# A change to a kernel

A Trainium2 kernel in raw Bass. Each change is traced through the code before it is run; then its result is given, and at the end why.

## The inputs

From the reference program:

~~~python
kernel_name = 'mk_hybrid_d1_jaxref_r8_3f8856'
~~~

The reference program's inputs, by name, type and shape:

~~~text
L0_attn_a_x: float32 [2, 1024, 128]
L0_attn_a_norm_w: float32 [128]
L0_attn_a_in_proj_w: float32 [512, 128]
L0_attn_a_conv_w: float32 [256, 1, 4]
L0_attn_a_conv_b: float32 [256]
L0_attn_a_x_proj_w: float32 [40, 256]
L0_attn_a_dt_proj_w: float32 [256, 8]
L0_attn_a_dt_proj_b: float32 [256]
L0_attn_a_A_log: float32 [256, 16]
L0_attn_a_D: float32 [256]
L0_attn_a_out_proj_w: float32 [128, 256]
L0_attn_b_norm_w: float32 [128]
L0_attn_b_in_proj_w: float32 [772, 128]
L0_attn_b_conv_w: float32 [512, 4]
L0_attn_b_conv_b: float32 [512]
L0_attn_b_dt_bias: float32 [4]
L0_attn_b_A_log: float32 [4]
L0_attn_b_D: float32 [4]
L0_attn_b_ssm_norm_w: float32 [256]
L0_attn_b_out_proj_w: float32 [128, 256]
L0_attn_b_post_norm_w: float32 [128]
L0_attn_b_gate_w: float32 [384, 128]
L0_attn_b_up_w: float32 [384, 128]
L0_attn_b_down_w: float32 [128, 384]
L0_ffn_gate_weight: float32 [8, 128]
L0_ffn_shared_gate_up: float32 [1876, 128]
L0_ffn_shared_down: float32 [128, 938]
L0_ffn_experts_gate_up: float32 [8, 1876, 128]
L0_ffn_experts_down: float32 [8, 128, 938]
~~~

## The kernel

This version passes the check below. Parts that the changes do not touch are left out, as marked.

~~~python
import itertools
from contextlib import ExitStack
import numpy as np
import concourse.bass as bass
from concourse import mybir
F32 = mybir.dt.float32
F32R = mybir.dt.float32r
I32 = mybir.dt.int32
ALU = mybir.AluOpType
ACT = mybir.ActivationFunctionType
AX = mybir.AxisListType
P = 128
BATCH, SEQ = 2, 1024
T = BATCH * SEQ
CH = 512
NCH = T // CH
# ... lines 17 to 21 left out
PADC = 4
PADDED = SEQ + PADC
EXPERTS = 8
INTER = 938
NI = 7
TAIL = INTER - NI * P
UT = 64
GU = 2 * NI * P + UT + TAIL
GW = 2 * INTER
TOP = 2
TT = T // P
TILES = NI + 1
RING = 3
SLOT_TILES = (TOP * T + EXPERTS * (P - 1)) // P
HALVES = (INTER // 2 + 1, INTER // 2 - 1)
EW = 2 * GW + 2 * TILES * P
NPRE = (NCH - 1) * TILES
# ... lines 39 to 54 left out
def cols(c):
    return slice(c * CH, (c + 1) * CH)
def load_stage(k, d):
# ... lines 58 to 65 left out
    k.ps = k.ctx.enter_context(nc.psum_tensor("ps", [P, 8, CH], F32))
# ... lines 67 to 75 left out
    k.raw_gu, k.sh_gu = k.twin("sh_gu", [P, 2, GU], k.ctx)
    k.raw_dn, k.sh_dn = k.twin("sh_dn", [P, TILES, 2, P], k.ctx)
# ... lines 78 to 81 left out
    k.gap_zero, k.shared_loaded = k.sem("gap_zero"), k.sem("shared_loaded")
    k.shared_high, k.shared_ready = k.sem("shared_high"), k.sem("shared_ready")
    consts_set = k.sem("consts_set")
    with nc.Block() as block:
        @block.sync
        def _(sp):
            for c in range(NCH):
                sp.dma_start(k.x[:, cols(c)], d["xT"][:, cols(c)]).then_inc(k.x_loaded[c], 16)
            sp.dma_start(k.vec[:, :], d["vec"]).then_inc(k.vec_loaded, 16)
            sp.dma_start(k.eye[:, :], d["eye"]).then_inc(k.eye_loaded, 16)
            sp.dma_start(k.fc[:, :], d["fc"].partition_broadcast(P)).then_inc(k.eye_loaded, 16)
            sp.dma_start(k.places[:, :], d["places"]).then_inc(k.eye_loaded, 16)
            sp.dma_start(k.masks[:, :, :], d["masks"]).then_inc(k.eye_loaded, 16)
            sp.dma_start(k.w_gate[:, :], d["w_gateF"]).then_inc(k.eye_loaded, 16)
        @block.gpsimd
        def _(pool):
# ... lines 98 to 110 stand in the diff
    sp.dma_start(k.raw_dn[:, 0:NI, 1, :], d["dn"][0, 0:NI * P, :].rearrange("(i p) m -> p i m", p=P))\
        .then_inc(k.shared_loaded, 16)
    sp.dma_start(k.raw_dn[0:TAIL, NI, 1, :], d["dn"][0, NI * P:INTER, :]).then_inc(k.shared_loaded, 16)
# ... lines 114 to 132 stand in the diff
    stage = ExitStack()
    sq = k.sb(tag + "_sq", [P, T], ctx=stage)
    rs = k.sb(tag + "_rs", [P, T], ctx=stage)
    mean_ready, centred, squared, var_ready, rstd_ready, normed, squared2, ms_ready, rms_ready, scaled, \
        high_ready, low_ready, log_done = [k.sem(f"{tag}_{n}", stage) for n in (
            "mean_ready centred squared var_ready rstd_ready normed squared2 ms_ready rms_ready scaled "
            "high_ready low_ready log_done").split()]
    final = out if out is not None else dst
    with stage, nc.Block() as block:
        if sync_part is not None:
            @block.sync
            def _(sp):
                sync_part(sp)
            @block.gpsimd
            def _(pool):
                pool_part(pool)
        @block.tensor
        def _(pe):
            if center:
                for c in range(NCH):
                    pe.wait_ge(k.x_loaded[c], 16)
                    nc.tensor.matmul(k.ps[:, c, :], k.ones[:, :], src[:, cols(c)], start=True, stop=True)\
                        .then_inc(mean_ready, 1)
                for c in range(NCH):
                    pe.wait_ge(squared, c + 1)
                    nc.tensor.matmul(k.ps[:, 4 + c, :], k.ones[:, :], sq[:, cols(c)], start=True, stop=True)\
                        .then_inc(var_ready, 1)
            if rms_eps is not None:
                for c in range(NCH):
                    pe.wait_ge(squared2, c + 1)
                    nc.tensor.matmul(k.ps[:, c, :], k.ones[:, :], sq[:, cols(c)], start=True, stop=True)\
                        .then_inc(ms_ready, 1)
            if tensor_part is not None:
                pe.wait_ge(log_done, NCH)
                for c in range(NCH):
                    pe.wait_ge(normed, c + 1)
                    tensor_part(pe, c)
        @block.scalar
        def _(act):
# ... lines 172 to 196 left out
            if split:
                for c in range(NCH):
                    act.wait_ge(scaled if rms_eps is not None else normed, c + 1)
                    nc.scalar.activation(split[0][:, cols(c)], final[:, cols(c)], ACT.Copy).then_inc(high_ready, 1)
        @block.vector
        def _(dve):
# ... lines 203 to 219 left out
            if split:
                for c in range(NCH):
                    dve.wait_ge(high_ready, c + 1)
                    nc.vector.tensor_tensor(split[1][:, cols(c)], final[:, cols(c)],
                                            split[0][:, cols(c)].bitcast(F32), ALU.subtract).then_inc(low_ready, 1)
    with nc.Block() as block:
        @block.sync
        def _(sp):
            for used in (mean_ready, centred, squared, var_ready, rstd_ready, normed, squared2, ms_ready, rms_ready,
                         scaled, high_ready, low_ready, log_done):
                sp.sem_clear(used)
def mixer_a_stage(k, d):
# ... lines 232 to 252 left out
    ps = k.ps
# ... lines 254 to 259 left out
    with nc.Block() as block:
        @block.sync
        def _(sp):
            sp.dma_start(taps[:, :, :].rearrange("p a b -> p (a b)"), d["tapsA"].partition_broadcast(P))\
                .then_inc(taps_loaded, 16)
            sp.dma_start(w_in[:, :], d["w_inA"]).then_inc(w_loaded, 16)
            sp.dma_start(w_x[:, :, :], d["w_xA"]).then_inc(w_loaded, 16)
            sp.dma_start(w_dt[32:40, :], d["w_dtA"]).then_inc(w_loaded, 16)
            sp.dma_start(w_out[:, :, :], d["w_outA"]).then_inc(w_loaded, 16)
            load_shared(k, d, sp)
            sp.dma_start(k.xn_rows[0:1, :], d["eye"][0:1, :]).then_inc(k.first_row, 16)
        @block.gpsimd
        def _(pool):
            nc.gpsimd.memset(xp[:, :, 0:PADC], 0.0).then_inc(pad_zero, 1)
            nc.gpsimd.memset(raw[:, :, 0:PADC], 0.0).then_inc(pad_zero, 1)
        @block.vector
        def _(dve):
            dve.wait_ge(k.eye_loaded, 80)
            nc.vector.tensor_tensor(k.cent[:, :], k.eye[:, :], k.ones[:, :], ALU.subtract)
            for half in range(2):
                src = k.eye[32 * half:32 * half + 32, 32 * half:32 * half + 32]
                nc.vector.tensor_copy(sel[32 * half:32 * half + 32, :, :],
# ... lines 282 to 290 stand in the diff
            pe.wait_ge(taps_ready, TAPS)
            pe.wait_ge(pad_zero, 2)
            def in_proj(c):
                b, t0 = divmod(c * CH, SEQ)
                for j in range(2 * FT):
# ... lines 296 to 298 left out
                    if j == 1:
                        for tap in range(TAPS):
                            off = PADC + t0 - (TAPS - 1) + tap
                            last = nc.tensor.matmul(ps[:, n % 4, :], w_tap[:, tap, :],
                                                    xp[:, b, off:off + CH], start=(tap == 0), stop=(tap == TAPS - 1))
                    else:
                        last = nc.tensor.matmul(ps[:, n % 4, :], w_in[:, j * P:(j + 1) * P],
                                                xp[:, b, PADC + t0:PADC + t0 + CH], start=True, stop=True)
                    last.then_inc(xz_ready, 1)
            def x_proj(c):
# ... lines 309 to 312 left out
                for f in range(FT):
                    last = nc.tensor.matmul(ps[0:40, 4, :], w_x[:, f, :], u[:, f, cols(c)],
                                            start=(f == 0), stop=(f == FT - 1))
                last.then_inc(bc_ready, 1)
# ... lines 317 to 364 left out
        def _(dve):
            dve.wait_ge(taps_loaded, 16)
            dve.wait_ge(w_loaded, 16 * 4)
# ... lines 368 to 385 left out
            for c in range(NCH):
# ... lines 387 to 392 left out
                nc.vector.tensor_tensor(rows[32:64, cols(c)], ps[0:32, 4, :],
                                        rows[0:32, cols(c)].bitcast(F32), ALU.subtract).then_inc(rows_done, 1)
# ... lines 395 to 420 left out
    Y, B, C, A, O = 0, 2, 4, 5, 7
    b_ready, c_ready, c_copied, decay_ready, bu_ready, scanned, saved, hc_ready, y_added, y_ready, yd_ready, \
        yz_ready, out_ready, res_ready, x_added = [sem(n) for n in (
# ... lines 424 to 427 left out
    with stage, nc.Block() as block:
        @block.tensor
        def _(pe):
# ... lines 431 to 460 left out
            def project(g):
                if g:
                    pe.wait_ge(res_ready, g)
                for f in range(FT):
                    pe.wait_ge(yz_ready, g * FT + f + 1)
                    last = nc.tensor.matmul(ps[:, O, :], w_out[:, f, :], yz[:, f, :], start=(f == 0), stop=(f == FT - 1))
                last.then_inc(out_ready, 1)
# ... lines 468 to 472 left out
        def _(act):
            def half_sequence(b, half):
                first = half == 0 and b == 0
                g = b * HALVES + half
                for n in range(NST):
                    for f in range(FT):
# ... lines 479 to 483 left out
                        if f == 0:
# ... lines 485 to 487 left out
                            nc.scalar.activation(c_sb[:, n % 2, :], ps[:, C, :], ACT.Copy).then_inc(c_copied, 1)
# ... lines 489 to 500 left out
        def _(dve):
# ... lines 502 to 541 left out
            def add(g):
                at = slice(g * CH, (g + 1) * CH)
                dve.wait_ge(out_ready, g + 1)
                nc.vector.tensor_tensor(yd[:, 0, :], ps[:, O, :], k.xn[:, at], ALU.add).then_inc(res_ready, 1)
                dve.wait_ge(res_ready, g + 1)
                nc.vector.tensor_tensor(k.x[:, at], k.x[:, at], yd[:, 0, :], ALU.add).then_inc(x_added, 1)
            for b in range(BATCH):
                for half in range(HALVES):
                    half_sequence(b, half)
            gate(BATCH * HALVES - 1)
# ... lines 552 to 557 stand in the diff
                for s in range(STEPS):
                    n, f = divmod(s, FT)
                    pool.wait_ge(scanned, g * STEPS + s + 1)
                    if f == 0:
                        pool.wait_ge(c_copied, g * NST + n + 1)
                    if not (first and s < DEPTH):
# ... lines 564 to 569 stand in the diff
    return counters, spent
def ffn_stage(k, d, which, tag, cleared, out=None):
    nc, ps = k.nc, k.ps
    stage, counters = ExitStack(), ExitStack()
# ... lines 574 to 579 left out
    raw_ring, ring = k.twin(tag + "_ring", [P, RING, EW], stage)
    x_hi, x_lo = [sb(n, [P, T], F32R) for n in ("x_hi", "x_lo")]
    prods = sb("prods", [P, 2, TILES * P])
    norm_sq, q_hi = k.twin(tag + "_q_hi", [P, 2, TILES * P], stage)
    norm_rs, q_lo = k.twin(tag + "_q_lo", [P, 2, TILES * P], stage)
# ... lines 585 to 589 left out
    logit, prob, chosen, rank, spare, place = [sb(n, [P, TT, EXPERTS]) for n in
# ... lines 591 to 600 left out
    GATHERS = 8
# ... lines 602 to 606 left out
    PAIRS, SLOTS = TOP * TT, SLOT_TILES + 1
# ... lines 608 to 611 left out
    both = rows[:, 0:PAIRS, :].rearrange("p (a t) m -> p a t m", a=TOP)
    x_loaded = sems(" ".join(f"x_loaded{b}" for b in range(GATHERS)))
    w_loaded = sems(" ".join(f"w_loaded{b}" for b in range(RING)))
    out_loaded = sems(" ".join(f"out_loaded{g}" for g in range(NCH)))
    centred, squared, var_ready, log_done, rstd_ready, normed, x_high, x_low, logits_ready, tokens_turned, \
# ... lines 617 to 619 left out
        prods_ready, prods_turned, q_high, q_low, cross_ready, outs_ready, both_ready, tokens_ready, out_added, \
        stored = sems(
            "centred squared var_ready log_done rstd_ready normed x_high x_low logits_ready tokens_turned "
            "tokens_copied rows_stored router_step exp_ready chosen_ready counts_ready spots_ready found_ready "
            "source_ready share_ready table_ready w_high w_ready g_ready gu_ready silu_done prod_done high_ready "
            "low_ready summed x_added rest_zero x_turned xt_high xt_low gates_ready ups_ready gates_silu "
            "prods_ready prods_turned q_high q_low cross_ready outs_ready both_ready tokens_ready out_added "
# ... lines 627 to 634 stand in the diff
    N = TT * EXPERTS
    FOUND = 3 * N
    at = L + TT
    thresholds = k.fc[:, L:at]
    numbers = k.fc[0:1, at:at + SLOT_TILES]
    ring_steps = k.fc[0:1, at + SLOT_TILES:at + SLOT_TILES + EXPERTS - 1]
    at += SLOT_TILES + EXPERTS - 1
    edges = k.fc[:, at:at + SLOTS + 1]
    lane_numbers = k.fc[:, at + SLOTS + 1:]
    def sq(c):
        return norm_sq[:, c // 2, (c % 2) * CH:(c % 2 + 1) * CH]
    def rs(c):
# ... lines 647 to 654 stand in the diff
    def k_of(i):
        return P if i < NI else TAIL
    def wide(v):
        return v[:, :].unsqueeze(2).to_broadcast([P, TT, EXPERTS])
    def down_of(ring, place):
        return ring[:, place, 2 * GW:EW].rearrange("p (i h m) -> p i h m", i=TILES, h=2)
    with stage, nc.Block() as block:
        @block.sync
        def _(sp):
            def load_expert(n):
                place = (n - 1) % RING
                low, dn, done = raw_ring[:, place, GW:2 * GW], down_of(raw_ring, place), w_loaded[place]
                sp.dma_start(low[:, 0:INTER], d["gu"][n - 1, :, 0:INTER]).then_inc(done, 16)
                sp.dma_start(low[:, INTER:GW], d["gu"][n - 1, :, INTER:GW]).then_inc(done, 16)
# ... lines 669 to 674 stand in the diff
                sp.sem_clear(used)
            for c in range(NCH):
                sp.wait_ge(tokens_copied, c + 1)
# ... lines 678 to 683 left out
            sp.wait_ge(table_ready, 1)
            for n in range(RING + 1, EXPERTS + 1):
                at = 2 * SLOT_TILES + n - RING
                first = sp.value_load(table[0:1, at:at + 1], min_val=1, max_val=SLOT_TILES)
                sp.wait_ge(summed, first + NPRE)
# ... lines 689 to 696 left out
            if out is not None:
                for g in range(NCH):
                    sp.wait_ge(out_added, g + 1)
                    sp.dma_start(out[:, cols(g)], k.x[:, cols(g)]).then_inc(stored, 16)
                sp.wait_ge(stored, 16 * NCH)
        @block.gpsimd
        def _(pool):
            def split_expert(n):
                place = (n - 1) % RING
                high, low, dn = ring[:, place, 0:GW], ring[:, place, GW:2 * GW], down_of(ring, place)
# ... lines 707 to 729 stand in the diff
                nc.gpsimd.indirect_dma_start(rows[:, j, :], None, k.xn_rows,
                                             bass.IndirectOffsetOnAxis(ap=source[:, j:j + 1], axis=0))\
                    .then_inc(x_loaded[j % GATHERS], 16)
            for n in range(RING + 1, EXPERTS + 1):
                split_expert(n)
            pool.wait_ge(share_ready, 1)
            for j in range(SLOT_TILES):
                pool.wait_ge(outs_ready, j + 1)
# ... lines 738 to 745 left out
        def _(pe):
# ... lines 747 to 755 left out
            def logits_of(c):
                pe.wait_ge(normed, c + 1)
                for t in range(4 * c, 4 * c + 4):
                    last = nc.tensor.matmul(ps[:, R, t * EXPERTS:(t + 1) * EXPERTS], k.xn[:, t * P:(t + 1) * P],
                                            k.w_gate[:, :], start=True, stop=True)
                last.then_inc(logits_ready, 1)
            def turn_tokens(c):
                if c:
                    pe.wait_ge(tokens_copied, c)
                for t in range(4):
                    last = nc.tensor.transpose(ps[:, XT, t * P:(t + 1) * P],
                                               k.xn[:, (4 * c + t) * P:(4 * c + t + 1) * P], k.eye[:, :])
                last.then_inc(tokens_turned, 1)
            def product(out, w_hi, w_lo, v_hi, v_lo, start, stop):
                nc.tensor.matmul(out, w_hi, v_hi, start=start, stop=False)
                nc.tensor.matmul(out, w_hi, v_lo, start=False, stop=False)
                return nc.tensor.matmul(out, w_lo, v_hi, start=False, stop=stop)
            def gate_up(q):
                c, i = divmod(q, TILES)
                xs = (x_hi[:, cols(c)], x_lo[:, cols(c)])
                pe.wait_ge(x_low, c + 1)
                if q < 2:
# ... lines 778 to 791 stand in the diff
                    product(ps[0:m, G + q % 2, :], k.sh_gu[:, 0, a:a + m], k.sh_gu[:, 1, a:a + m], *xs, True, True)\
# ... lines 793 to 804 stand in the diff
                nc.tensor.matmul(ps[:, R, N:2 * N], k.masks[:, 0, :], flat, start=True, stop=True)
                nc.tensor.matmul(ps[:, R, 2 * N:3 * N], k.one[:, :], flat, start=True, stop=True)\
                    .then_inc(counts_ready, 1)
            def find_tokens():
                pe.wait_ge(spots_ready, 1)
                for b in range(PAIRS):
                    last = nc.tensor.matmul(ps[:, R, FOUND:FOUND + 3 * SLOTS], lanes[:, b, :],
                                            spots[:, b, :, :].rearrange("p w j -> p (w j)"),
                                            start=(b == 0), stop=(b == PAIRS - 1))
                last.then_inc(found_ready, 1)
            def turn_products(j):
# ... lines 816 to 818 left out
                for i in range(TILES):
                    last = nc.tensor.transpose(ps[:, TR + i // 4, (i % 4) * P:(i % 4 + 1) * P],
                                               prods[:, j % 2, i * P:(i + 1) * P], k.eye[:, :])
                    if i % 4 == 3:
# ... lines 823 to 848 stand in the diff
                if j >= 1:
                    turn_products(j - 1)
                experts = pe.value_load(table[0:1, j:j + 1], min_val=1, max_val=EXPERTS)
                place = ring_place(j)
                pe.wait_ge(w_ready, experts)
                pe.wait_ge(xt_low, j + 1)
                for half in range(2):
                    for up in range(2):
# ... lines 857 to 861 left out
                        nc.tensor.matmul(out, xt[:, 1, j % 2, :], w_hi, start=False, stop=True)\
                            .then_inc(ups_ready if up else gates_ready, 1)
# ... lines 864 to 869 left out
            variance(2)
            variance(3)
            logits_of(0)
# ... lines 873 to 882 stand in the diff
                if q == 4:
                    count()
                if q == 13:
# ... lines 886 to 888 left out
            down(NPRE - 2)
            down(NPRE - 1)
            pe.wait_ge(x_added, 2)
            pe.wait_ge(table_ready, 1)
# ... lines 893 to 897 left out
            gate_up(NPRE)
            gate_up(NPRE + 1)
            down_tile(SLOT_TILES - 1)
            for q in range(NPRE + 2, NQ):
                gate_up(q)
                down(q - 2)
            down(NQ - 2)
# ... lines 905 to 914 stand in the diff
        def _(act):
            def square(c):
                act.wait_ge(centred, c + 1)
# ... lines 918 to 924 left out
            def split_x(c):
                act.wait_ge(normed, c + 1)
                nc.scalar.activation(x_hi[:, cols(c)], k.xn[:, cols(c)], ACT.Copy).then_inc(x_high, 1)
            def copy_tokens(c):
                act.wait_ge(tokens_turned, c + 1)
                nc.scalar.activation(tokens[:, 4 * c:4 * c + 4, :].rearrange("p t m -> p (t m)"), ps[:, XT, :], ACT.Copy)\
                    .then_inc(tokens_copied, 1)
            def silu(q):
                m = k_of(q % TILES)
                act.wait_ge(g_ready, q + 1)
                if q >= 2:
                    act.wait_ge(prod_done, q - 1)
                nc.scalar.activation(gate_at(q, m), ps[0:m, G + q % 2, :], ACT.Silu).then_inc(silu_done, 1)
            def high(q):
                m = k_of(q % TILES)
                act.wait_ge(prod_done, q + 1)
                if 4 <= q < NPRE:
# ... lines 942 to 948 stand in the diff
                    nc.scalar.activation(q_hi[:, j % 2, half * CH:(half + 1) * CH], ps[:, TR + half, :], ACT.Copy)\
                        .then_inc(q_high, 1)
            def crossed(j):
                act.wait_ge(summed, NPRE + j + 1)
                nc.scalar.activation(cross[:, j % 2, :], ps[:, Y2, P:2 * P], ACT.Copy, scale=share[:, j:j + 1])\
                    .then_inc(cross_ready, 1)
            def tile(j):
                act.wait_ge(x_turned, j + 1)
                nc.scalar.activation(xt[:, 0, j % 2, :], ps[:, XB, 0:P], ACT.Copy).then_inc(xt_high, 1)
# ... lines 958 to 1007 left out
        def _(dve):
# ... lines 1009 to 1014 left out
            def normalise(c):
                dve.wait_ge(rstd_ready, c + 1)
                nc.vector.tensor_tensor(k.xn[:, cols(c)], ps[:, c, :], rs(c), ALU.mult).then_inc(normed, 1)
            def x_rest(c):
                dve.wait_ge(x_high, c + 1)
                nc.vector.tensor_tensor(x_lo[:, cols(c)], k.xn[:, cols(c)], x_hi[:, cols(c)].bitcast(F32),
                                        ALU.subtract).then_inc(x_low, 1)
# ... lines 1022 to 1158 left out
            def fill_table():
# ... lines 1160 to 1179 left out
                nc.vector.tensor_copy(table[:, SLOT_TILES:2 * SLOT_TILES], found[:, :]).then_inc(table_ready, 1)
                yield
            def find_sources():
                dve.wait_ge(found_ready, 1)
                V, HI, LO = [ps[:, R, FOUND + w * SLOTS:FOUND + w * SLOTS + SLOT_TILES] for w in range(3)]
                nc.vector.tensor_copy(source[:, :], V).then_inc(source_ready, 1)
                then(nc.vector.tensor_copy(share[:, :], HI))
                then(nc.vector.scalar_tensor_tensor(out=empty[:, :], in0=V, scalar=0.5, in1=k.places[:, PAIRS:],
                                                    op0=ALU.is_lt, op1=ALU.mult))
                settled()
                then(nc.vector.scalar_tensor_tensor(out=back[:, :], in0=V, scalar=-1.0, in1=empty[:, :],
                                                    op0=ALU.add, op1=ALU.add))
                nc.vector.tensor_tensor(share[:, :], share[:, :], LO, ALU.add).then_inc(share_ready, 1)
            def product(q):
                c, i = divmod(q, TILES)
                m = k_of(i)
# ... lines 1196 to 1211 stand in the diff
                dve.wait_ge(summed, done if done <= NPRE else done + SLOT_TILES)
                nc.vector.tensor_tensor(k.x[:, cols(c)], k.x[:, cols(c)], ps[:, SUMS[c], :], ALU.add)\
                    .then_inc(x_added, 1)
            def evac(j):
                for half in range(2):
                    dve.wait_ge(q_high, 2 * j + half + 1)
                    a = slice(half * CH, (half + 1) * CH)
                    nc.vector.tensor_tensor(q_lo[:, j % 2, a], ps[:, TR + half, :], q_hi[:, j % 2, a].bitcast(F32),
                                            ALU.subtract).then_inc(q_low, 1)
            def finish(j):
                dve.wait_ge(cross_ready, j + 1)
                nc.vector.scalar_tensor_tensor(out=rows[:, j, :], in0=ps[:, Y2, 0:P], scalar=share[:, j:j + 1],
                                               in1=cross[:, j % 2, :], op0=ALU.mult, op1=ALU.add)\
                    .then_inc(outs_ready, 1)
            def tile(j):
# ... lines 1227 to 1234 stand in the diff
                    evac(j - 1)
                for half in range(2):
                    dve.wait_ge(gates_silu, 2 * j + half + 1)
                    dve.wait_ge(ups_ready, 2 * j + half + 1)
# ... lines 1239 to 1248 stand in the diff
            for q in range(NPRE):
                steps = 2 if q < 7 else 1
                product(q)
                for _ in range(steps):
                    next(routing, None)
                if q:
# ... lines 1255 to 1270 stand in the diff
            evac(SLOT_TILES - 1)
            product(NPRE)
            finish(SLOT_TILES - 1)
            for q in range(NPRE + 1, NQ):
                product(q)
                low(q - 1)
            low(NQ - 1)
            add(NCH - 1)
            for g in range(NCH):
# ... lines 1280 to 1286 stand in the diff
    nc, ps = k.nc, k.ps
    stage = ExitStack()
    sb = lambda name, shape, dt=F32, ctx=None: k.sb("b_" + name, shape, dt, ctx=ctx or stage)
    sem = lambda name: k.sem("b_" + name)
    HEADS, HD = 4, 64
# ... lines 1292 to 1294 left out
    xs, bT, cT = conv[:, 0:2, :], conv[:, 2, :], conv[:, 3, :]
# ... lines 1296 to 1314 left out
        def _(sp):
            sp.dma_start(taps[:, :, :].rearrange("p a b -> p (a b)"), d["tapsB"].partition_broadcast(P))\
                .then_inc(loaded, 16)
            sp.dma_start(w_in[:, :], d["w_inB"]).then_inc(loaded, 16)
            sp.dma_start(w_out[:, :, :], d["w_outB"]).then_inc(loaded, 16)
            sp.dma_start(head_rows[:, :, :].rearrange("p a b -> p (a b)"), d["headsB"].partition_broadcast(P))\
                .then_inc(loaded, 16)
            for used in spent:
                sp.sem_clear(used)
        @block.gpsimd
        def _(pool):
            nc.gpsimd.memset(xp[:, :, 0:PADC], 0.0).then_inc(pad_zero, 1)
            nc.gpsimd.memset(raw[:, :, :, 0:PADC], 0.0).then_inc(pad_zero, 1)
# ... lines 1328 to 1330 left out
    with pre, nc.Block() as block:
        @block.tensor
        def _(pe):
            pe.wait_ge(loaded, 16 * 4)
            pe.wait_ge(pad_zero, 1)
            for t in range(TT):
                b, t0 = divmod(t * P, SEQ)
                last = nc.tensor.matmul(ps[:, 4, t * HEADS:(t + 1) * HEADS], xp[:, b, PADC + t0:PADC + t0 + P],
                                        w_in[:, 2 * DI + 2 * P:], start=True, stop=True)
            last.then_inc(dt_ready, 1)
            pe.wait_ge(taps_ready, TAPS)
            for c in range(NCH):
                b, t0 = divmod(c * CH, SEQ)
                for j in range(JT):
# ... lines 1345 to 1347 left out
                    if j == JT - 1:
                        for tap in range(TAPS):
                            off = PADC + t0 - (TAPS - 1) + tap
                            last = nc.tensor.matmul(ps[:, n % 4, :], w_tap[:, tap, :], xp[:, b, off:off + CH],
                                                    start=(tap == 0), stop=(tap == TAPS - 1))
                    else:
                        at = (FT + j) * P if j < RAW else (j - RAW) * P
                        last = nc.tensor.matmul(ps[:, n % 4, :], w_in[:, at:at + P],
                                                xp[:, b, PADC + t0:PADC + t0 + CH], start=True, stop=True)
                    last.then_inc(xz_ready, 1)
# ... lines 1358 to 1444 left out
    D, E, F, TR, Y, S, M = 0, 1, 2, 3, 4, 6, 7
# ... lines 1446 to 1452 left out
    with ssd, nc.Block() as block:
        @block.tensor
        def _(pe):
# ... lines 1456 to 1474 left out
            def chunk_outputs(c):
# ... lines 1476 to 1481 left out
                for h in range(HEADS):
                    out = ps[HD * (h % 2):HD * (h % 2) + HD, Y + h // 2, (c % 4) * P:(c % 4 + 1) * P]
                    nc.tensor.matmul(out, x_dt[:, c % 2, h, :], mix[:, c % 2, h, :], start=True, stop=False)
                    last = nc.tensor.matmul(out, state[:, c % 2, h, :], c_in[:, c % 2, h, :], start=False, stop=True)
# ... lines 1486 to 1490 left out
            def mean_squares(g):
# ... lines 1492 to 1494 left out
                for f in range(FT):
                    last = nc.tensor.matmul(ps[:, M, :], k.ones[:, :], sq[:, f, :], start=(f == 0), stop=(f == FT - 1))
# ... lines 1497 to 1621 left out
    with post, nc.Block() as block:
        @block.tensor
        def _(pe):
            for f in range(FT):
                last = nc.tensor.matmul(ps[:, M, :], k.ones[:, :], sq[:, f, :], start=(f == 0), stop=(f == FT - 1))
            last.then_inc(last_ready, 1)
            for c in range(NCH):
                for f in range(FT):
                    last = nc.tensor.matmul(ps[:, c, :], w_out[:, f, :], y[:, f, cols(c)],
                                            start=(f == 0), stop=(f == FT - 1))
                last.then_inc(out_ready, 1)
        @block.scalar
        def _(act):
            for c in range(NCH - 1):
                nc.scalar.activation(mean_square[:, cols(c)], mean_square[:, cols(c)], ACT.Ln, bias=k.eps6[:, 0:1])\
                    .then_inc(log_done, 1)
            act.wait_ge(last_ready, 1)
            nc.scalar.activation(mean_square[:, cols(NCH - 1)], ps[:, M, :], ACT.Ln, bias=k.eps6[:, 0:1],
                                 scale=P / DI).then_inc(log_done, 1)
            for c in range(NCH):
                act.wait_ge(log_done, c + 1)
                nc.scalar.activation(mean_square[:, cols(c)], mean_square[:, cols(c)], ACT.Exp, scale=-0.5)\
                    .then_inc(rms_ready, 1)
        @block.vector
        def _(dve):
            def add(c):
                dve.wait_ge(out_done, c + 1)
                nc.vector.tensor_tensor(k.xn[:, cols(c)], k.xn[:, cols(c)], out[:, cols(c)], ALU.add)\
                    .then_inc(res_done, 1)
            for c in range(NCH):
                dve.wait_ge(out_ready, c + 1)
                dve.wait_ge(rms_ready, c + 1)
                nc.vector.tensor_tensor(out[:, cols(c)], ps[:, c, :], mean_square[:, cols(c)], ALU.mult)\
                    .then_inc(out_done, 1)
                if c:
                    add(c - 1)
            add(NCH - 1)
# ... lines 1659 to 1664 left out
    raw_loaded, w_high, w_ready = sem("mlp_raw_loaded"), sem("mlp_w_high"), sem("mlp_w_ready")
# ... lines 1666 to 1678 left out
    G, U, O = 0, 2, 4
    g_ready, u_ready, gate_done, prod_done, high_ready, low_ready, tile_summed, \
        total_ready, x_added = [sem("mlp_" + n) for n in (
            "g_ready u_ready gate_done prod_done high_ready low_ready tile_summed "
            "total_ready x_added").split()]
    with stage, mlp, nc.Block() as block:
        @block.tensor
        def _(pe):
            def product(out, a, v_hi, v_lo, start, stop):
                nc.tensor.matmul(out, w_hi[:, a:a + P], v_hi, start=start, stop=False)
                nc.tensor.matmul(out, w_hi[:, a:a + P], v_lo, start=False, stop=False)
                return nc.tensor.matmul(out, w_lo[:, a:a + P], v_hi, start=False, stop=stop)
            def down(q):
# ... lines 1692 to 1694 left out
                pe.wait_ge(low_ready, q + 1)
                product(ps[:, O + c % 2, :], (2 * MT + i) * P, p_hi[:, q % 4, :], p_lo[:, q % 4, :],
                        i == 0, i == MT - 1).then_inc(tile_summed, 1)
            pe.wait_ge(w_ready, 1)
            for q in range(NCH * MT):
                c, i = divmod(q, MT)
                if q >= 2:
                    pe.wait_ge(prod_done, q - 1)
                xh, xl = x_hi[:, cols(c)], x_lo[:, cols(c)]
                product(ps[:, G + q % 2, :], i * P, xh, xl, True, True).then_inc(g_ready, 1)
                product(ps[:, U + q % 2, :], (MT + i) * P, xh, xl, True, True).then_inc(u_ready, 1)
# ... lines 1706 to 1710 left out
        def _(act):
            def high(q):
                act.wait_ge(prod_done, q + 1)
                if q >= 4:
                    act.wait_ge(tile_summed, q - 3)
                nc.scalar.activation(p_hi[:, q % 4, :], prod[:, q % 2, :], ACT.Copy).then_inc(high_ready, 1)
            for q in range(NCH * MT):
                act.wait_ge(g_ready, q + 1)
                nc.scalar.activation(gate[:, q % 2, :], ps[:, G + q % 2, :], ACT.Silu).then_inc(gate_done, 1)
                if q:
                    high(q - 1)
            high(NCH * MT - 1)
        @block.vector
        def _(dve):
            def low(q):
                dve.wait_ge(high_ready, q + 1)
                nc.vector.tensor_tensor(p_lo[:, q % 4, :], prod[:, q % 2, :], p_hi[:, q % 4, :].bitcast(F32),
                                        ALU.subtract).then_inc(low_ready, 1)
            def finish(c):
                dve.wait_ge(tile_summed, (c + 1) * MT)
                if c >= 2:
                    dve.wait_ge(x_added, c - 1)
# ... lines 1733 to 1735 left out
                nc.vector.tensor_tensor(k.x[:, cols(c)], k.x[:, cols(c)], total[:, c % 2, :], ALU.add)\
                    .then_inc(x_added, 1)
            for q in range(NCH * MT):
                dve.wait_ge(gate_done, q + 1)
                dve.wait_ge(u_ready, q + 1)
                if q >= 2:
                    dve.wait_ge(low_ready, q - 1)
                nc.vector.tensor_tensor(prod[:, q % 2, :], gate[:, q % 2, :], ps[:, U + q % 2, :], ALU.mult)\
                    .then_inc(prod_done, 1)
# ... lines 1745 to 1760 left out
        g_counters, _ = ffn_stage(k, d, 1, "g", [], out)
        g_counters.close()
def layout(i):
# ... lines 1764 to 1789 left out
    m["w_guB"] = np.concatenate([a("L0_attn_b_gate_w"), a("L0_attn_b_up_w")]).T
    m["w_dnB"] = a("L0_attn_b_down_w").T.reshape(3, P, P).transpose(1, 0, 2).reshape(P, 3 * P)
    gu = np.concatenate([a("L0_ffn_shared_gate_up")[None], a("L0_ffn_experts_gate_up")])
    full = NI * P
    m["gu_shared"] = np.concatenate([gu[0, :full], gu[0, INTER:INTER + full], gu[0, full:INTER],
                                     gu[0, INTER + full:]]).T
    w0 = HALVES[0]
    m["gu"] = np.concatenate([gu[1:, :w0], gu[1:, INTER:INTER + w0], gu[1:, w0:INTER], gu[1:, INTER + w0:]], axis=1)\
        .transpose(0, 2, 1)
    m["dn"] = np.concatenate([a("L0_ffn_shared_down")[None], a("L0_ffn_experts_down")]).transpose(0, 2, 1)
    m["w_gateF"] = a("L0_ffn_gate_weight").T
    more = np.arange(TT) * P
    more[0] = -1
    place = np.arange(EXPERTS) % RING
    m["fc"] = np.concatenate([np.arange(EXPERTS, 0, -1), more, np.arange(SLOT_TILES), np.diff(place),
                              np.arange(SLOT_TILES + 2) * P, np.arange(P) - P]).astype(np.float32)
    row = np.arange(P)[:, None]
    m["places"] = np.concatenate([1 + np.arange(TOP * TT) * P + row, 1 + TOP * T + np.arange(SLOT_TILES) * P + row],
                                 axis=1).astype(np.float32)
# ... lines 1809 to 1820 left out
~~~

## The check

Each version is built for the chip and then run in the instruction-level simulator with its race detector on. The run must end, and the outputs must be finite and agree with the reference within bounds. A version can fail by a data race, a semaphore race, a deadlock, NaN or inf, wrong values, a read of memory that it has not written, or a refusal by the build. The simulator fills memory that was never written with NaN and refuses most reads of bytes that still belong to an earlier tile.

## Change 1, to the kernel above

~~~diff
--- before.py
+++ after.py
@@ -98,13 +98,14 @@
             nc.gpsimd.memset(k.one[:, :], 1.0)
             nc.gpsimd.memset(k.raw_gu[:, 1, 2 * NI * P + TAIL:2 * NI * P + UT], 0.0)\
                 .then_inc(k.gap_zero, 1)
+            nc.gpsimd.memset(k.raw_dn[:, NI, 1, :], 0.0).then_inc(k.gap_zero, 1)
         @block.vector
         def _(dve):
             nc.vector.memset(k.ones[:, :], 1.0 / P)
             nc.vector.memset(k.eps5[:, :], 1e-5)
             nc.vector.memset(k.eps6[:, :], 1e-6).then_inc(consts_set, 1)
 def load_shared(k, d, sp):
-    sp.wait_ge(k.gap_zero, 1)
+    sp.wait_ge(k.gap_zero, 2)
     n = 2 * NI * P + TAIL
     sp.dma_start(k.raw_gu[:, 1, 0:n], d["gu_shared"][:, 0:n]).then_inc(k.shared_loaded, 16)
     sp.dma_start(k.raw_gu[:, 1, GU - TAIL:GU], d["gu_shared"][:, n:n + TAIL]).then_inc(k.shared_loaded, 16)
@@ -114,19 +115,23 @@
 def split_shared(k, pool):
     nc = k.nc
     pool.wait_ge(k.shared_loaded, 64)
-    pool.wait_ge(k.gap_zero, 1)
-    nc.gpsimd.tensor_copy(k.sh_gu[:, 0, :], k.raw_gu[:, 1, :]).then_inc(k.shared_high, 1)
-    nc.gpsimd.tensor_copy(k.sh_dn[:, 0:NI, 0, :], k.raw_dn[:, 0:NI, 1, :]).then_inc(k.shared_high, 1)
-    nc.gpsimd.tensor_copy(k.sh_dn[0:TAIL, NI, 0, :], k.raw_dn[0:TAIL, NI, 1, :]).then_inc(k.shared_high, 1)
-    pool.wait_ge(k.shared_high, 1)
-    nc.gpsimd.tensor_tensor(k.sh_gu[:, 1, :], k.raw_gu[:, 1, :], k.sh_gu[:, 0, :].bitcast(F32),
-                            ALU.subtract).then_inc(k.shared_ready, 1)
-    pool.wait_ge(k.shared_high, 2)
-    nc.gpsimd.tensor_tensor(k.sh_dn[:, 0:NI, 1, :], k.raw_dn[:, 0:NI, 1, :],
-                            k.sh_dn[:, 0:NI, 0, :].bitcast(F32), ALU.subtract).then_inc(k.shared_ready, 1)
+    pool.wait_ge(k.gap_zero, 2)
+    for a in (0, GU // 2):
+        nc.gpsimd.tensor_copy(k.sh_gu[:, 0, a:a + GU // 2], k.raw_gu[:, 1, a:a + GU // 2]).then_inc(k.shared_high, 1)
+        yield
+    nc.gpsimd.tensor_copy(k.sh_dn[:, :, 0, :], k.raw_dn[:, :, 1, :]).then_inc(k.shared_high, 1)
+    yield
     pool.wait_ge(k.shared_high, 3)
-    nc.gpsimd.tensor_tensor(k.sh_dn[0:TAIL, NI, 1, :], k.raw_dn[0:TAIL, NI, 1, :],
-                            k.sh_dn[0:TAIL, NI, 0, :].bitcast(F32), ALU.subtract).then_inc(k.shared_ready, 1)
+    for a in range(0, GU, 475):
+        b = min(a + 475, GU)
+        nc.gpsimd.tensor_tensor(k.sh_gu[:, 1, a:b], k.raw_gu[:, 1, a:b], k.sh_gu[:, 0, a:b].bitcast(F32),
+                                ALU.subtract).then_inc(k.shared_ready, 1)
+        yield
+    for i in (0, TILES // 2):
+        j = i + TILES // 2
+        nc.gpsimd.tensor_tensor(k.sh_dn[:, i:j, 1, :], k.raw_dn[:, i:j, 1, :], k.sh_dn[:, i:j, 0, :].bitcast(F32),
+                                ALU.subtract).then_inc(k.shared_ready, 1)
+        yield
 def norm_stage(k, tag, src, dst, center, eps, weight=None, rms_eps=None, out=None, split=None,
                sync_part=None, pool_part=None, tensor_part=None):
     nc = k.nc
@@ -282,9 +287,6 @@
                                       src.unsqueeze(2).to_broadcast([32, 32, P])).then_inc(sel_set, 1)
     norm_stage(k, "na", k.x, k.xn, True, k.eps5, weight=k.vec[:, VA_NORM:VA_NORM + 1], rms_eps=k.eps5, out=xp)
     with nc.Block() as block:
-        @block.gpsimd
-        def _(pool):
-            split_shared(k, pool)
         @block.tensor
         def _(pe):
             pe.wait_ge(w_loaded, 16 * 4)
@@ -552,6 +554,7 @@
             add(BATCH * HALVES - 1)
         @block.gpsimd
         def _(pool):
+            shared = split_shared(k, pool)
             def half_sequence(b, half):
                 first = half == 0 and b == 0
                 g = b * HALVES + half
@@ -564,6 +567,8 @@
                         pool.wait_ge(y_added, g * STEPS + s - DEPTH + 1)
                     nc.gpsimd.tensor_tensor(hc[:, s % DEPTH, :], h[:, s % DEPTH, :], c_sb[:, n % 2, :], ALU.mult)\
                         .then_inc(hc_ready, 1)
+                    if s % 4 == 3:
+                        next(shared, None)
             for b in range(BATCH):
                 for half in range(HALVES):
                     half_sequence(b, half)
@@ -627,8 +632,10 @@
             "stored")
     sent = k.outputs_sent
     sent_before = 16 * SLOT_TILES * which
-    G, U, R, XT = 0, 2, 6, 7
-    SUMS = (4, 5, 7, 4)
+    G, R, XT = 0, 6, 5
+    UPS = (2, 3, 7)
+    SUMS = (4, 5, 4, 4)
+    LAST = (5, 6, 0, 1)
     XB, TR, Y2 = 4, 5, 7
     NQ = NCH * TILES
     L = EXPERTS
@@ -647,8 +654,8 @@
         return norm_rs[:, c // 2, (c % 2) * CH:(c % 2 + 1) * CH]
     def gate_at(q, m):
         return prods[0:m, 0, (q % 2) * CH:(q % 2 + 1) * CH]
-    def prod_at(q, m):
-        return prods[0:m, 1, (q % 2) * CH:(q % 2 + 1) * CH]
+    def up_at(q, m):
+        return ps[0:m, UPS[q % 3], :]
     def p_at(half, q, m):
         n = (q if q < NPRE else q + 2) % 4
         return half[0:m, n // 2, (n % 2) * CH:(n % 2 + 1) * CH]
@@ -669,6 +676,7 @@
                 sp.dma_start(dn[:, 0:NI, 1, :], d["dn"][n, 0:NI * P, :].rearrange("(i p) m -> p i m", p=P))\
                     .then_inc(done, 16)
                 sp.dma_start(dn[0:TAIL, NI, 1, :], d["dn"][n, NI * P:INTER, :]).then_inc(done, 16)
+            sp.wait_ge(rest_zero, 1)
             load_expert(1)
             load_expert(2)
             for used in cleared:
@@ -707,23 +715,22 @@
                 raw, raw_dn = raw_ring[:, place, GW:2 * GW], down_of(raw_ring, place)
                 pool.wait_ge(w_loaded[place], 64 * ((n - 1) // RING + 1))
                 nc.gpsimd.tensor_copy(high, raw).then_inc(w_high, 1)
-                nc.gpsimd.tensor_copy(dn[:, 0:NI, 0, :], raw_dn[:, 0:NI, 1, :]).then_inc(w_high, 1)
-                nc.gpsimd.tensor_copy(dn[0:TAIL, NI, 0, :], raw_dn[0:TAIL, NI, 1, :]).then_inc(w_high, 1)
-                pool.wait_ge(w_high, 3 * n - 2)
+                nc.gpsimd.tensor_copy(dn[:, :, 0, :], raw_dn[:, :, 1, :]).then_inc(w_high, 1)
+                pool.wait_ge(w_high, 2 * n - 1)
                 nc.gpsimd.tensor_tensor(low, raw, high.bitcast(F32), ALU.subtract)
-                pool.wait_ge(w_high, 3 * n - 1)
-                nc.gpsimd.tensor_tensor(dn[:, 0:NI, 1, :], raw_dn[:, 0:NI, 1, :], dn[:, 0:NI, 0, :].bitcast(F32),
-                                        ALU.subtract)
-                pool.wait_ge(w_high, 3 * n)
-                nc.gpsimd.tensor_tensor(dn[0:TAIL, NI, 1, :], raw_dn[0:TAIL, NI, 1, :],
-                                        dn[0:TAIL, NI, 0, :].bitcast(F32), ALU.subtract).then_inc(w_ready, 1)
+                pool.wait_ge(w_high, 2 * n)
+                nc.gpsimd.tensor_tensor(dn[:, :, 1, :], raw_dn[:, :, 1, :], dn[:, :, 0, :].bitcast(F32),
+                                        ALU.subtract).then_inc(w_ready, 1)
+            pool.wait_ge(rest_zero, 1)
+            pool.wait_ge(table_ready, 1)
             split_expert(1)
-            split_expert(2)
             pool.wait_ge(k.first_row, 16)
             pool.wait_ge(rows_stored, 16 * TOP * NCH)
             pool.wait_ge(source_ready, 1)
             for j in range(SLOT_TILES):
-                if j == GATHERS:
+                if j == 4:
+                    split_expert(2)
+                if j == 16:
                     split_expert(3)
                 if j >= GATHERS:
                     pool.wait_ge(x_loaded[j % GATHERS], 16 * (j // GATHERS))
@@ -778,14 +785,18 @@
                     pe.wait_ge(normed, 3 + q)
                 else:
                     pe.wait_ge(prod_done, q - 1)
+                if q >= 3:
+                    pe.wait_ge(low_ready, q - 2)
                 if q == NPRE:
                     pe.wait_ge(prods_ready, 2 * SLOT_TILES)
+                if q == NPRE + 2:
+                    pe.wait_ge(outs_ready, SLOT_TILES)
                 if i < NI:
                     a = i * P
                     product(ps[:, G + q % 2, :], k.sh_gu[:, 0, a:a + P], k.sh_gu[:, 1, a:a + P], *xs, True, True)\
                         .then_inc(g_ready, 1)
                     a += NI * P
-                    product(ps[:, U + q % 2, :], k.sh_gu[:, 0, a:a + P], k.sh_gu[:, 1, a:a + P], *xs, True, True)\
+                    product(up_at(q, P), k.sh_gu[:, 0, a:a + P], k.sh_gu[:, 1, a:a + P], *xs, True, True)\
                         .then_inc(gu_ready, 1)
                 else:
                     a, m = 2 * NI * P, UT + TAIL
@@ -793,12 +804,13 @@
                         .then_inc(g_ready, 1)
             def down(q):
                 c, i = divmod(q, TILES)
+                if q == TILES:
+                    pe.wait_ge(tokens_copied, NCH)
                 if q == 2 * TILES:
-                    pe.wait_ge(tokens_copied, NCH)
+                    pe.wait_ge(x_added, 1)
                 pe.wait_ge(low_ready, q + 1)
-                m = k_of(i)
-                product(ps[:, SUMS[c], :], k.sh_dn[0:m, i, 0, :], k.sh_dn[0:m, i, 1, :],
-                        p_at(q_hi, q, m), p_at(q_lo, q, m), i == 0, i == TILES - 1).then_inc(summed, 1)
+                product(ps[:, SUMS[c], :], k.sh_dn[:, i, 0, :], k.sh_dn[:, i, 1, :],
+                        p_at(q_hi, q, P), p_at(q_lo, q, P), i == 0, i == TILES - 1).then_inc(summed, 1)
             def count():
                 pe.wait_ge(chosen_ready, 1)
                 flat = chosen[:, :, :].rearrange("p t e -> p (t e)")
@@ -823,26 +835,26 @@
                         last.then_inc(prods_turned, 1)
             def ring_place(j):
                 return pe.value_load(table[0:1, SLOT_TILES + j:SLOT_TILES + j + 1], min_val=0, max_val=RING - 1)
-            def in_ring(place, a, b, m=P):
-                return ring[0:m, bass.ds(place, 1), a:b].rearrange("p r m -> p (r m)")
+            def in_ring(place, a, b):
+                return ring[:, bass.ds(place, 1), a:b].rearrange("p r m -> p (r m)")
             def down_tile(j):
                 place = ring_place(j)
                 pe.wait_ge(q_low, 2 * j + 2)
                 if j:
                     pe.wait_ge(outs_ready, j)
-                else:
-                    pe.wait_ge(x_added, 3)
                 for i in range(TILES):
-                    m, a, w = k_of(i), slice(i * P, (i + 1) * P), 2 * GW + 2 * i * P
-                    nc.tensor.matmul(ps[:, Y2, 0:2 * P], q_hi[0:m, j % 2, a], in_ring(place, w, w + 2 * P, m),
+                    a, w = slice(i * P, (i + 1) * P), 2 * GW + 2 * i * P
+                    nc.tensor.matmul(ps[:, Y2, 0:2 * P], q_hi[:, j % 2, a], in_ring(place, w, w + 2 * P),
                                      start=(i == 0), stop=False, skip_group_check=True)
-                    last = nc.tensor.matmul(ps[:, Y2, 0:P], q_lo[0:m, j % 2, a], in_ring(place, w, w + P, m),
+                    last = nc.tensor.matmul(ps[:, Y2, 0:P], q_lo[:, j % 2, a], in_ring(place, w, w + P),
                                             start=False, stop=(i == TILES - 1), skip_group_check=True)
                 last.then_inc(summed, 1)
             def tile(j):
                 pe.wait_ge(x_loaded[j % GATHERS], 16 * (j // GATHERS + 1))
                 if j:
                     pe.wait_ge(xt_low, j)
+                else:
+                    pe.wait_ge(x_added, 3)
                 nc.tensor.transpose(ps[:, XB, 0:P], rows[:, j, :], k.eye[:, :]).then_inc(x_turned, 1)
                 if j >= 2:
                     down_tile(j - 2)
@@ -873,10 +885,10 @@
             turn_tokens(0)
             logits_of(1)
             logits_of(2)
-            pe.wait_ge(k.shared_ready, 3)
+            pe.wait_ge(k.shared_ready, 6)
             for q in range(NPRE):
                 gate_up(q)
-                if q == 1:
+                if q == 0:
                     logits_of(3)
                 if 0 < q < NCH:
                     turn_tokens(q)
@@ -905,10 +917,8 @@
             down(NQ - 1)
             for g in range(NCH):
                 pe.wait_ge(both_ready, g + 1)
-                if g == NCH - 1:
-                    pe.wait_ge(out_added, 1)
                 for t in range(4):
-                    last = nc.tensor.transpose(ps[:, 5 + g % 3, t * P:(t + 1) * P], both[:, 0, 4 * g + t, :],
+                    last = nc.tensor.transpose(ps[:, LAST[g], t * P:(t + 1) * P], both[:, 0, 4 * g + t, :],
                                                k.eye[:, :])
                 last.then_inc(tokens_ready, 1)
         @block.scalar
@@ -942,7 +952,7 @@
                     act.wait_ge(summed, q - 3)
                 if q >= NPRE:
                     act.wait_ge(summed, SLOT_TILES + max(NPRE, q - 3))
-                nc.scalar.activation(p_at(q_hi, q, m), prod_at(q, m), ACT.Copy).then_inc(high_ready, 1)
+                nc.scalar.activation(p_at(q_hi, q, m), up_at(q, m), ACT.Copy).then_inc(high_ready, 1)
             def evac(j):
                 for half in range(2):
                     act.wait_ge(prods_turned, 2 * j + half + 1)
@@ -1196,16 +1206,16 @@
                 dve.wait_ge(silu_done, q + 1)
                 if i < NI:
                     dve.wait_ge(gu_ready, c * NI + i + 1)
-                    up = ps[:, U + q % 2, :]
+                    up = up_at(q, m)
                 else:
                     up = ps[UT:UT + TAIL, G + q % 2, :]
-                if q >= 2:
-                    dve.wait_ge(low_ready, q - 1)
-                nc.vector.tensor_tensor(prod_at(q, m), gate_at(q, m), up, ALU.mult).then_inc(prod_done, 1)
+                if q >= 3:
+                    dve.wait_ge(low_ready, q - 2)
+                nc.vector.tensor_tensor(up_at(q, m), gate_at(q, m), up, ALU.mult).then_inc(prod_done, 1)
             def low(q):
                 m = k_of(q % TILES)
                 dve.wait_ge(high_ready, q + 1)
-                nc.vector.tensor_tensor(p_at(q_lo, q, m), prod_at(q, m), p_at(q_hi, q, m).bitcast(F32), ALU.subtract)\
+                nc.vector.tensor_tensor(p_at(q_lo, q, m), up_at(q, m), p_at(q_hi, q, m).bitcast(F32), ALU.subtract)\
                     .then_inc(low_ready, 1)
             def add(c):
                 done = (c + 1) * TILES
@@ -1227,8 +1237,6 @@
                 dve.wait_ge(xt_high, j + 1)
                 nc.vector.tensor_tensor(xt[:, 1, j % 2, :], ps[:, XB, 0:P], xt[:, 0, j % 2, :].bitcast(F32),
                                         ALU.subtract).then_inc(xt_low, 1)
-                if j == 0:
-                    add(2)
                 if j >= 2:
                     finish(j - 2)
                 if j >= 1:
@@ -1239,10 +1247,11 @@
                     nc.vector.tensor_tensor(prods[:, j % 2, half * H0:half * H0 + HALVES[half]],
                                             gates[:, half, 0:HALVES[half]], ps[:, 2 * half + 1, 0:HALVES[half]],
                                             ALU.mult).then_inc(prods_ready, 1)
+            nc.vector.memset(raw_ring[:, :, EW - P:EW], 0.0).then_inc(rest_zero, 1)
             normalise(0)
             normalise(1)
+            normalise(2)
             x_rest(0)
-            normalise(2)
             normalise(3)
             softmax()
             routing = itertools.chain(route(), locate(), fill_table())
@@ -1255,16 +1264,16 @@
                     low(q - 1)
                 for _ in range(steps):
                     next(routing, None)
-                if q in (2, 9, 17):
-                    x_rest(1 + q // 8)
+                if q in (2, 8, 10):
+                    x_rest(1 + q // 5)
+                if q == 16:
+                    find_sources()
                 if q in (11, 19):
                     add(q // 8 - 1)
             low(NPRE - 1)
-            for _ in routing:
-                pass
-            dve.wait_ge(low_ready, NPRE)
+            dve.wait_ge(prod_done, NPRE)
             nc.vector.memset(prods[:, :, INTER:], 0.0).then_inc(rest_zero, 1)
-            find_sources()
+            add(2)
             for j in range(SLOT_TILES):
                 tile(j)
             finish(SLOT_TILES - 2)
@@ -1280,7 +1289,7 @@
                 dve.wait_ge(tokens_ready, g + 1)
                 if g == NCH - 1:
                     dve.wait_ge(x_added, NCH)
-                nc.vector.tensor_tensor(k.x[:, cols(g)], k.x[:, cols(g)], ps[:, 5 + g % 3, :], ALU.add)\
+                nc.vector.tensor_tensor(k.x[:, cols(g)], k.x[:, cols(g)], ps[:, LAST[g], :], ALU.add)\
                     .then_inc(out_added, 1)
     return counters, spent
 def mixer_b_stage(k, d, spent):
~~~

### Trace

1. Hunks in order.
- Setup: a second `gap_zero` increment, from a memset of `raw_dn[:, NI, 1, :]`; `load_shared` waits for 2.
- `split_shared` becomes a generator; `shared_high` ends at 3, `shared_ready` changes its total.
- The mixer A projection block loses its pool part; the scan block drives the generator at `s % 4 == 3`.
- FFN banks: `XT` 7→5, `UPS = (2, 3, 7)`, `SUMS = (4, 5, 4, 4)`, `LAST = (5, 6, 0, 1)`; `prod_at` in SBUF gives way to `up_at` in PSUM.
- SP waits for `rest_zero` 1 before the expert loads.
- `split_expert` copies all 8 down tiles, with two `w_high` increments; pool waits for `table_ready`; experts 2 and 3 move to j = 4 and 16.
- PE: new waits in `gate_up`, `down` and `tile`; `down` and `down_tile` contract over 128 rows; `shared_ready` 6; `logits_of(3)` after q = 0.
- ACT `high`, DVE `product` and `low` use `up_at`.
- DVE: early ring memset, reordered `normalise`, `x_rest`, `find_sources`, `add(2)`; the drain of `routing` goes.

2. Generator counts. TAIL = 938 − 896 = 42 and GU = 1792 + 64 + 42 = 1898. Copies start at 0 and 949, each 949 wide, so all 1898 columns are covered. `range(0, GU, 475)` gives 0, 475, 950, 1425, the last ending at 1898: four increments. The down halves 0:4 and 4:8 give two. `shared_ready` reaches 6, matching `pe.wait_ge(k.shared_ready, 6)`. Copies give `shared_high` 3, matching the wait. The body needs nine `next` calls. The 40-row `x_proj` output, with `w_dt` on 8 rows, suggests 16 states; with FT = 2 that is 32 steps, or 8 calls per half sequence and 32 over four. Even one third of that would do. Closed.

3. Does the generator read loaded bytes? Its first `next` emits the waits for `shared_loaded` 64 and `gap_zero` 2. The memset of the tail cell precedes the 42-row DMA through `sp.wait_ge(k.gap_zero, 2)`. Rows 42 to 127 are zero in both halves after the split (0 − 0). Each subtract reads what the same partitions hold, after `shared_high` 3. Sound.

4. `rest_zero`. The ring memset covers EW−128:EW in all three places, exactly tile 7, h = 1. SP loads after the first increment, so the 42-row DMA lands on zeros. `split_expert` copies zero to h = 0 and leaves 0 − 0 in h = 1, so a reload of rows 0:42 still finds zeros below. `w_high` is 2 per expert: waits 2n−1 and 2n agree.
The second increment follows the `prods` memset. If an unseen wait for `rest_zero` 1 guards `turn_products`, it now passes early. Is the memset still ordered? The transposes also need the products, and `prods_ready` comes from later DVE instructions; the Trainium skill states that ScalarE/VectorE queues are strict FIFO, and `split_expert` relies on the same engine-order property by signalling only its last subtract. The memset itself waits for `prod_done` 24, so every `gate_at` read is complete. No gap shown.

5. Stale rows in 128-row `down`. At q = 7, `high` writes 42 rows of slot 3; rows 42:128 hold q = 3, full height. q = 15 and 23 find q = 11 and 19. At q = 31, n = 33 % 4 = 1, last filled by q = 27 (29 % 4 = 1). `q_lo` follows the same slots. Finite values meet zero weights, so no NaN and no change in sum.

6. `up_at` lifetime. q = 0 writes banks 0 and 2 after `normed` 3; q = 1 writes 1 and 3 after `normed` 4; these are the banks `normalise` reads. q = 2 takes 7. q = 3 reuses 2 after `low_ready` 1, and `low(0)` follows `high(0)` through `high_ready`, so both readers are done. At q = 7 the PE writes no up bank: up sits at partitions 64:106 of bank 1, and DVE writes bank UPS[1] = 3 after its own `low_ready` 5, thus after `low(4)`, the prior user. Each DVE instruction has one PSUM tensor input, and its writes are fp32, both legal.
Could the new wait cycle? `gate_up(q)` needs `low(q-3)`, issued in DVE iteration q−2 after `product(q-2)`, whose inputs are from earlier PE work. No cycle.

7. Sum and token banks. `turn_tokens` uses bank 5 until `tokens_copied` 4; `down(8)` waits for it before writing bank 5. `down(16)` reuses bank 4 after `x_added` 1, which `add(0)` gives at DVE q = 11, needing `summed` 8; PE `down(7)` comes before. `add(1)` at q = 19 needs `summed` 16, from `down(15)`. Fine. `tile(0)` writes bank 4 only after `x_added` 3; DVE runs `add(2)` before its `tile(0)`, needing only `summed` 24.
Bank 5 at first use: did ACT finish reading a variance there? The variance banks are in left-out lines. Bank 6 is already written by `logits_of(0)` just before; what orders the logarithms cannot be shown here.

8. Second phase. `gate_up(24)` and `gate_up(25)` use 0/2 and 1/3 after `prods_ready` 78 (SLOT_TILES = 5112 // 128 = 39). q = 26 needs bank 7 = Y2, guarded by `outs_ready` 39; DVE issues `finish(38)` right after `product(24)`, and `down_tile(38)` precedes q = 26 on PE. q = 27 needs `low_ready` 25 from DVE iteration 25. No cycle.
`LAST`: banks 5 and 6 were last used by TR, read before `q_low`; banks 0 and 1 were freed once `down(31)` waited for `low_ready` 32. The bank-5 reuse wait is no longer needed because all four banks differ. `x_added` 4 still guards the last column.

9. DVE reordering. `1 + q // 5` for 2, 8, 10 gives 1, 2, 3. `x_rest(3)` now waits for `x_high` 4 at q = 10, formerly 17. If ACT issued `split_x(3)` only after a silu beyond q = 12, this would lock; those ACT lines are left out and unchanged. Open risk.
`find_sources` at q = 16 waits for `found_ready`. `product(16)` needed `gate_up(16)`, so PE is past its q = 13 branch, the likely site of `find_tokens`. Its reads of bank 6 precede TR+1 writes via `prods_ready`.

10. Removed drain of `routing`. The loop makes 7·2 + 17 = 31 `next` calls. If the chain has more yields, `table_ready` is never raised and PE and pool hang. The yields stand in omitted lines; by q = 16 there have been 24, and nothing printed shows an excess. `fill_table` emits its last increment before its final yield, so no extra call is needed.

11. Pool order. `table_ready` does not depend on pool in the printed lines; expert 1 splits before the gathers. Gathers wait only on DMA counts, rows and source, so splits at j = 4 and 16 come without dependence on progress through PE's `tile(j)` loop. `w_ready` still rises in expert order. `logits_of(3)` after q = 0 needs only `normed` 4, and DVE issues `normalise(3)` before `softmax()`. Closed.

12. Weighing. No printed access is unordered. The remaining exposure is hang-shaped: the 31 routing steps and the ACT position of `split_x(3)`. The riskiest new access is the reuse of the in-place PSUM product bank, closed by `pe.wait_ge(low_ready, q - 2)`. The forecast is a pass.

Verdict before the run: it passes the check (chance of passing: 75 in 100).

### Result

The version read memory that it had not written, or went out of bounds.

~~~text
RuntimeError: Attempt to read data for sbuf tensor f_ring (id: 49) accessed memory that's potentially conflicting with
  - f_ring_rounded (line 48, 
~~~

## Trying a fix

The message names a read through `f_ring`, the raw view of the expert ring, of bytes that conflict with `f_ring_rounded`, its rounded twin. It is cut after "line 48", which falls in a left-out part, so the reading instruction is inferred. The ring memset writes the tail's h = 1 tile raw once. `split_expert(1)` then overwrites all 128 rows of it through the rounded view. Expert 4 uses place (4 - 1) % 3 = 0 again, but its DMA rewrites only rows 0:42 raw. The changed `raw_dn[:, :, 1, :]` therefore reads rows 42:128 that belong to the twin; step 4 counted their zero values only. A repair must read the tail at full height on first loads and at `TAIL` rows on reloads. Re-zeroing would need new ordering before the DMA. `split_shared` runs once and is free of this slip.

~~~diff
--- before.py
+++ after.py
@@ -716,10 +716,15 @@
                 pool.wait_ge(w_loaded[place], 64 * ((n - 1) // RING + 1))
                 nc.gpsimd.tensor_copy(high, raw).then_inc(w_high, 1)
-                nc.gpsimd.tensor_copy(dn[:, :, 0, :], raw_dn[:, :, 1, :]).then_inc(w_high, 1)
-                pool.wait_ge(w_high, 2 * n - 1)
+                m = P if n <= RING else TAIL
+                nc.gpsimd.tensor_copy(dn[:, 0:NI, 0, :], raw_dn[:, 0:NI, 1, :]).then_inc(w_high, 1)
+                nc.gpsimd.tensor_copy(dn[0:m, NI, 0, :], raw_dn[0:m, NI, 1, :]).then_inc(w_high, 1)
+                pool.wait_ge(w_high, 3 * n - 2)
                 nc.gpsimd.tensor_tensor(low, raw, high.bitcast(F32), ALU.subtract)
-                pool.wait_ge(w_high, 2 * n)
-                nc.gpsimd.tensor_tensor(dn[:, :, 1, :], raw_dn[:, :, 1, :], dn[:, :, 0, :].bitcast(F32),
-                                        ALU.subtract).then_inc(w_ready, 1)
+                pool.wait_ge(w_high, 3 * n - 1)
+                nc.gpsimd.tensor_tensor(dn[:, 0:NI, 1, :], raw_dn[:, 0:NI, 1, :], dn[:, 0:NI, 0, :].bitcast(F32),
+                                        ALU.subtract)
+                pool.wait_ge(w_high, 3 * n)
+                nc.gpsimd.tensor_tensor(dn[0:m, NI, 1, :], raw_dn[0:m, NI, 1, :],
+                                        dn[0:m, NI, 0, :].bitcast(F32), ALU.subtract).then_inc(w_ready, 1)
             pool.wait_ge(rest_zero, 1)
             pool.wait_ge(table_ready, 1)
~~~

Experts 1 to 3 still round all 128 tail rows, which leaves zeros in both halves of each place. Later experts read raw only the 42 rows their DMA wrote, while the 128-row matmuls find rounded zeros below. Three `w_high` increments per expert match the waits 3n - 2, 3n - 1 and 3n. Faults hidden after the first reload, in the later bank reuse or a left-out `rest_zero` wait, remain possible, but the printed order speaks for a pass. Chance of passing: 85 in 100.

The patched version passed the check.

The pass bears out the inferred read: with reload tails read raw only on rows 0:42, the refusal is gone. The patch only quiets the check: the rows it no longer reads on a reload already hold zeros in both halves, so the matmuls see the same values with or without it. It was not run on a chip. It gives up the merged eight-tile copy and subtract, even for experts 1 to 3. "A repair must read the tail at full height on first loads and at `TAIL` rows on reloads" is too strong: zero-padding `m["dn"]` and loading every tail row on each reload would be another repair.

## Why change 1 failed

The deciding rule is the check's: it refuses most reads of bytes that still belong to another tile, the reads of `split_expert` among them, and a right value does not lift it. Before the change, `raw_dn[0:TAIL, NI, 1, :]` protected these lines, because the tail copy and subtract read only rows that the DMA had just rewritten under the raw name. By the code the refused bytes hold the zero wanted, and the reload waits on `summed`, so this read would not harm a chip.

On a chip. Only the checker objects to this; by the code and the pages no harm to the result on a chip follows (not run).

The trace in hindsight. Step 4 stood on the exact spot: "leaves 0 − 0 in h = 1, so a reload of rows 0:42 still finds zeros below." It checked the value and assumed that value was enough, without following the name from writer to next reader. The `k.twin` line, the ring period of 3, the 42-row DMA and the 128-row read are all printed, and the check states the ownership rule.

Step 4 also closed the early `rest_zero` question. Its ground is that the transposes need `prods_ready`, which comes from later DVE instructions; citing `split_expert` only says that other code does the same. The patched version keeps that early increment and passes, so the check found no fault in it.

Step 12 then named two hangs as the remaining exposure, with no printed evidence for either, and the PSUM product bank as the riskiest access; it did not name the ring. The counts of 39 tiles and `prods_ready` 78 hold. Step 10's 31 routing calls do not: the loop body runs `for _ in range(steps): next(routing, None)` twice, once after `product(q)` and once after `low(q - 1)`, so there are 2 × (7·2 + 17) = 62 calls, and 48 rather than 24 when `find_sources` is reached at q = 16.

To carry over. When an operand over two-name (raw and rounded) ring memory is widened past what each reload writes, follow the last writer's name for the extra partitions into the second use of a place, not just their value. A one-time memset covers only the first use if the split overwrites it under the other name.
